# A change to a kernel

A Trainium2 kernel in raw Bass. Each change is traced through the code before it is run; then its result is given, and at the end why.

## The inputs

From the reference program:

~~~python
kernel_name = 'mk_conv_preact_d2_conv_nchw512_r2_f55387'
~~~

The reference program's inputs, by name, type and shape:

~~~text
x: float32 [16, 256, 32, 32]
L0_conv_conv_w: float32 [64, 256, 1, 1]
L0_conv_conv_b: float32 [64]
L0_conv_conv_k_w: float32 [1, 2, 1, 1]
L0_conv_conv_k_b: float32 [1]
L0_conv_conv_k2_w: float32 [1, 2, 1, 1]
L0_conv_conv_k2_b: float32 [1]
L0_conv_conv_kernel_w: float32 [25, 1, 1, 1]
L0_conv_conv_kernel_b: float32 [25]
L0_conv_conv_kernel2_w: float32 [9, 1, 1, 1]
L0_conv_conv_kernel2_b: float32 [9]
L0_conv_adap_bias: float32 [64]
L0_conv_atrous_bias: float32 [64]
L0_conv_fuse_w: float32 [256, 128, 1, 1]
L0_conv_fuse_b: float32 [256]
L1_conv_Wq: float32 [256, 256]
L1_conv_Wkv: float32 [512, 256]
L1_conv_Wout_w: float32 [256, 256]
L1_conv_Wout_b: float32 [256]
L1_conv_rel_h: float32 [31, 16]
L1_conv_rel_w: float32 [31, 16]
~~~

## The kernel

This version passes the check below.

~~~python
from contextlib import ExitStack
import numpy as np
import concourse.bass as bass
from concourse import mybir
F32 = mybir.dt.float32
BF16 = mybir.dt.bfloat16
ALU = mybir.AluOpType
ACT = mybir.ActivationFunctionType
AX = mybir.AxisListType
N, C, H, W = 16, 256, 32, 32
HW = H * W
HALF = HW // 2
NC2 = C // 128
CM = 64
GROUP = 8
EPS = 1e-5
BATCH = 4
BATCHES = N // BATCH
PAIRS = N // 2
PITCH = W + 2
PLANE = (H // 2 + 1) * PITCH
RING = 12
CG, NG = 8, 8
DX = 5
SLOTS = 2 * DX
KP = SLOTS * CG
PASSES = 3
KINDS = 4
TERMS = PASSES * KINDS
SPAN = (H // 2 + 2) * PITCH
RUN = SPAN - 2
GSET = 4 * SPAN
GRING, WRING = 3, 3
QUAD = 32
WSET = PASSES * 4 * QUAD
VALS = 2 * 4 * TERMS
WIN = 16
KEYS = WIN * WIN
IN0, IN1 = 8, 24
CHAINS = ((0, 1, 2, 3), (4, 5, 6, 7), (8, 9, 10, 11), (12, 13), (14,), (15,))
CHAIN_OF = {n: b for b, images in enumerate(CHAINS) for n in images}
EARLY = 3
LATE_AT = 3
BY_VECTOR = ((N - 2, 1), (N - 1, 1))
STATS = [4 * (n + 1) for n in range(N - 2)] + [4 * N - 6, 4 * N - 4]
CONST = 128 + 8 + 8
LOADC = 256 + 80 + 8
def build(nc, x, first, loads, fusion, tables, wkv, wout_t, out):
    with ExitStack() as ctx:
        def sb(name, shape, dt=F32):
            return ctx.enter_context(nc.sbuf_tensor(name, shape, dt))
        def pb(name, size):
            return ctx.enter_context(nc.psum_tensor(name, [128, size], F32))
        def sem(name):
            return ctx.enter_context(nc.semaphore(name))
        xs = sb("xs", [128, N * NC2 * HW])
        fc = sb("fc", [128, 2 + RING * PLANE + PITCH + 2])
        gs = sb("gs", [128, GRING * GSET])
        wd = sb("wd", [128, WRING * WSET])
        y = sb("y", [128, HW])
        cst = sb("cst", [128, CONST])
        used = [2 * GSET]
        def early(*shape):
            size = int(np.prod(shape))
            used[0] += size
            ap = gs[:, used[0] - size:used[0]]
            names = "abcde"[:len(shape)]
            return ap.rearrange(f"p ({' '.join(names)}) -> p {' '.join(names)}", **dict(zip(names, shape)))
        wv, wot, ldc, tm, gx = early(512), early(512), early(LOADC), early(5 * 2 * TERMS), early(NG * N)
        bst, sq = early(BATCH, NC2, 2, 6), early(BATCHES * 4)
        gmean, gneg, gvar, rstd, cenx = (early(BATCHES, BATCH, NC2) for _ in range(5))
        gm, gmr = early(NC2, N), early(BATCHES, NC2, BATCH)
        gmat, eye, sel, gmask = cst[:, 0:128], cst[0:KP, 128:136], ldc[0:CM, 256:336], ldc[0:CM, 336:344]
        cw = ldc[:, 0:256].rearrange("p (c m) -> p c m", c=NC2)
        cb, yb, fb, wb, own, other = (cst[:, a:b] for a, b in (
            (136, 137), (137, 138), (138, 140), (140, 142), (142, 143), (143, 144)))
        fw = sb("fw", [128, 2 * C])
        wk, bk, mix_a, mix_c, mix_d = (tm[0:KP, 2 * TERMS * i:2 * TERMS * (i + 1)] for i in range(5))
        awq = sb("awq", [128, 2 * TERMS])
        cwq = sb("cwq", [128, 2 * TERMS])
        dtq = sb("dtq", [128, 2 * TERMS])
        dall = sb("dall", [128, VALS])
        vals = sb("vals", [128, 2 * VALS])
        gr = sb("gr", [128, NG * N])
        gsum = sb("gsum", [128, NG])
        nwb1 = sb("nwb1", [128, NC2])
        nwb2 = sb("nwb2", [128, NC2])
        wbk = sb("wbk", [128, NC2])
        mv = sb("mv", [128, N, NC2, 2])
        fbias = sb("fbias", [128, N])
        acc = sb("acc", [128, N, NC2, 2])
        blk = sb("blk", [128, N * NC2, 3, 3])
        minus_half = sb("minus_half", [128, NC2 * BATCH])
        b6 = sb("b6", [128, 2, 2, 6])
        mvl = sb("mvl", [128, 2, 2])
        at = sb("at", [128, NC2 * C])
        chain = [sb(f"chain{b}", [128, 216]) for b in range(2)]
        def part(b, o, size):
            return chain[b % 2][:, o:o + size]
        cmean, cneg, cvar, crstd, cshift = ([part(b, 8 * i, 8) for b in range(2)] for i in range(5))
        wrow, wsum, cen, gnw, vec = ([part(b, o, n) for b in range(2)]
                                     for o, n in ((40, 48), (88, 32), (120, 32), (152, 32), (184, 32)))
        wlate = sb("wlate", [128, NC2 * BATCH * CM])
        wsc = [t.rearrange("p (c j m) -> p c j m", c=NC2, j=BATCH)
               for t in (y[:, 0:512], y[:, 512:1024], y[:, 0:512], wlate[:, :])]
        junkl = [wd[:, 512 * b:512 * (b + 1)].bitcast(BF16) for b in range(2)]
        junk = sb("junk", [128, HW], BF16)
        py = [pb(f"py{b}", HW) for b in range(2)]
        pf = pb("pf", NC2 * HW)
        s_const = sem("first_constants_loaded")
        s_fw = sem("fusion_weights_loaded")
        s_tm = sem("tap_tables_loaded")
        s_x = [sem(f"x_loaded{n}") for n in range(N + 1)]
        s_attw = sem("attention_weights_loaded")
        s_gs = [sem(f"shifted_copies_loaded{b}") for b in range(GRING)]
        s_dve = sem("dve_step")
        s_pool = sem("pool_step")
        s_half = sem("minus_half_ready")
        s_bias = sem("statistic_biases_ready")
        s_zero = sem("pads_zeroed")
        s_gin = sem("channel_stats_ready")
        s_xs = sem("x_sums_ready")
        s_gout = sem("group_stats_done")
        s_var = sem("variance_ready")
        s_rstd = sem("rstd_ready")
        s_gmr = sem("shift_ready")
        s_wsc = sem("scaled_weights_ready")
        s_pbias = sem("shift_product_done")
        s_fbias = sem("f_bias_ready")
        s_fmm = sem("f_products_done")
        s_fev = sem("f_stored")
        s_gm = sem("pixel_means_ready")
        s_ybias = sem("fusion_bias_product_done")
        s_fb = sem("fusion_bias_ready")
        s_gmm = sem("g_product_done")
        s_gx = sem("g_spread")
        s_rep = sem("g_copied_to_slots")
        s_gall = sem("g_and_d_ready")
        s_wd0 = sem("first_weights_ready")
        s_wd = sem("weights_ready")
        s_taps = sem("taps_done")
        s_ya = sem("first_half_stored")
        s_y = sem("y_ready")
        s_fuse = sem("fusion_done")
        s_res = sem("x1_part_ready")
        s_stat = sem("x1_statistic_done")
        s_statd = sem("x1_statistic_done_by_vector")
        s_blk = sem("block_sums_ready")
        s_atm = sem("attention_product_done")
        s_at = sem("attention_matrix_ready")
        s_grp = sem("x1_group_sums_done")
        s_cvar = sem("x1_variance_ready")
        s_gnw = sem("window_means_ready")
        s_att = sem("inner_vectors_done")
        s_vec = sem("inner_vectors_stored")
        s_inner = sem("inner_blocks_added")
        s_innerd = sem("inner_blocks_added_by_vector")
        s_store = sem("stored")
        def x1(n, c):
            return xs[:, (n * NC2 + c) * HW:(n * NC2 + c + 1) * HW]
        def image(ap):
            return ap.rearrange("p (r c) -> p r c", c=W)
        def channel_values(t):
            return t.rearrange("p (s j q o) -> p s j q o", s=2, j=PASSES, q=4)
        def table(t, s):
            return t[0:KP, TERMS * s:TERMS * (s + 1)].rearrange("p (j o) -> p j o", j=PASSES).unsqueeze(2).to_broadcast(
                [KP, PASSES, 4, KINDS])
        def per_group(ap):
            return ap.unsqueeze(1).unsqueeze(3).to_broadcast([KP, PASSES, 4, KINDS])
        def g_of(n, s):
            return per_group(gr[0:KP, 4 * N * s + n:4 * N * (s + 1):N])
        def diagonals(h, j0, j1):
            return wd[0:KP, h % WRING * WSET + 128 * j0:h % WRING * WSET + 128 * j1].rearrange("p (t m) -> p t m", m=CG)
        def spread(v, h, j0, j1):
            o = 4 * TERMS * (h % 2)
            return v[:, o + 16 * j0:o + 16 * j1].unsqueeze(2).to_broadcast([KP, 16 * (j1 - j0), CG])
        def eyes(j0, j1):
            return eye.unsqueeze(1).to_broadcast([KP, 16 * (j1 - j0), CG])
        def by_parity(ap):
            return ap.rearrange("p (a t w) -> p t a w", t=2, w=W)
        GSUMS, SHIFT, GPIX, GREP, YBIAS = 0, HALF, 3 * HALF, 3 * HALF + 32, 3 * HALF + 160
        def small(b):
            if b >= EARLY:
                return py[(b - EARLY) % 2][:, 0:HALF]
            return py[CHAINS[b][-1] % 2][:, 0:HALF]
        def products(b):
            if b >= EARLY:
                return py[(b - EARLY) % 2][:, HALF:HW]
            return py[(CHAINS[b][-1] + 1) % 2][:, 0:HALF]
        def quad(r):
            return slice(QUAD * r, QUAD * (r + 1))
        LO, HI = slice(0, 64), slice(64, 128)
        x_v = x.rearrange("n (c p) h w -> p (n c) (h w)", p=128)
        out_v = out.rearrange("n (c p) h w -> p (n c) (h w)", p=128)
        def add_inner(engine, n):
            b = CHAIN_OF[n]
            size = len(CHAINS[b])
            v = vec[b % 2][:, 0:8 * size].rearrange("p (c j w) -> p c j w", c=NC2, j=size)
            j = n - CHAINS[b][0]
            for c in range(NC2):
                img = image(x1(n, c))
                for k in range(2):
                    rows = img[:, IN0 + 8 * k:IN0 + 8 * k + 8, IN0:IN1].rearrange("p r (b c) -> p r b c", b=2)
                    vecs = v[:, c, j, 2 * k:2 * k + 2].unsqueeze(1).unsqueeze(3)
                    ins = engine.tensor_tensor(rows, rows, vecs.to_broadcast([128, 8, 2, 8]), ALU.add)
            return ins
        block = ctx.enter_context(nc.Block())
        @block.sync
        def _(sp):
            sp.dma_start(wv.rearrange("p (k c) -> p k c", k=2),
                         wkv[C:2 * C, :].rearrange("(k p) c -> p k c", p=128)).then_inc(s_attw, 16)
            sp.dma_start(wot.rearrange("p (k o) -> p k o", k=2),
                         wout_t.rearrange("(k p) o -> p k o", p=128)).then_inc(s_attw, 16)
            for n in range(N - 1):
                sp.dma_start(xs[:, n * NC2 * HW:(n + 1) * NC2 * HW].rearrange("p (c f) -> p c f", c=NC2),
                             x_v[:, n * NC2:(n + 1) * NC2, :]).then_inc(s_x[n], 16)
            for c in range(NC2):
                sp.dma_start(x1(N - 1, c), x_v[:, (N - 1) * NC2 + c, :]).then_inc(s_x[N - 1 + c], 16)
            sp.wait_ge(s_zero, 3)
            def copies(h):
                n, part_ = h // 2, h % 2
                sp.wait_ge(s_fev, n + 1)
                if h == 2:
                    sp.wait_ge(s_rep, 1)
                    sp.wait_ge(s_wsc, BATCHES)
                if h >= GRING:
                    sp.wait_ge(s_taps, h - GRING + 1)
                for q in range(4):
                    rows = fc[4 * part_ + q:128:NG, n % RING * PLANE:n % RING * PLANE + RUN]
                    step = rows.ap[0][0]
                    src = bass.AP(rows.tensor, rows.offset, [[step, 2 * CG], [1, DX], [1, RUN]])
                    o = h % GRING * GSET + q * SPAN
                    sp.dma_start(gs[0:KP, o:o + RUN], src).then_inc(s_gs[h % GRING], 16)
            def store_rows(n, r0, r1):
                src = xs[:, n * NC2 * HW:(n + 1) * NC2 * HW].rearrange("p (c f) -> p c f", c=NC2)
                sp.dma_start(out_v[:, n * NC2:(n + 1) * NC2, r0 * W:r1 * W],
                             src[:, :, r0 * W:r1 * W]).then_inc(s_store, 16)
            def outer(n):
                sp.wait_ge(s_res, 4 * n + 4)
                store_rows(n, 0, IN0)
                store_rows(n, IN1, H)
            def inner(n):
                if n < N - 2:
                    sp.wait_ge(s_inner, n + 1)
                else:
                    sp.wait_ge(s_innerd, n - (N - 3))
                store_rows(n, IN0, IN1)
            copies(0)
            copies(1)
            sp.dma_start(fw[:, :], fusion).then_inc(s_fw, 16)
            for n in range(1, N):
                copies(2 * n)
                copies(2 * n + 1)
                if n >= 3:
                    outer(n - 3)
                for b, images in enumerate(CHAINS):
                    if n - images[-1] in (5, 6):
                        for m in images[2 * (n - images[-1] - 5):][:2]:
                            inner(m)
            for n in range(N - 3, N):
                outer(n)
            for m in range(CHAINS[2][0], N):
                inner(m)
            sp.wait_ge(s_store, 16 * 3 * N)
        @block.gpsimd
        def _(pool):
            steps = [0]
            def link(ins):
                steps[0] += 1
                ins.then_inc(s_pool, 1)
                pool.wait_ge(s_pool, steps[0])
            pool.memset(minus_half[:, :], -0.5).then_inc(s_half, 1)
            pool.memset(fc[:, 0:2 + RING * PLANE].rearrange("p (r c) -> p r c", c=2)[:, 0::PITCH // 2, :],
                        0.0).then_inc(s_zero, 1)
            pool.memset(fc[:, 2:2 + RING * PLANE].rearrange("p (i f) -> p i f", i=RING)[:, :, 0:W], 0.0).then_inc(s_zero, 1)
            pool.memset(fc[:, 2 + RING * PLANE:], 0.0).then_inc(s_zero, 1)
            pool.wait_ge(s_half, 1)
            pool.wait_ge(s_const, 32)
            for k in range(BATCHES):
                pool.wait_ge(s_var, k + 1)
                pool.tensor_tensor(rstd[:, k].rearrange("p j c -> p (j c)"), gvar[:, k].rearrange("p j c -> p (j c)"),
                                   minus_half[:, :], ALU.pow).then_inc(s_rstd, 1)
                pool.wait_ge(s_rstd, k + 1)
                pool.tensor_tensor(gmr[:, k].rearrange("p c j -> p j c"), gmean[:, k], rstd[:, k],
                                   ALU.mult).then_inc(s_gmr, 1)
                if k == 2:
                    pool.wait_ge(s_fmm, BATCH)
                pool.tensor_tensor(wsc[k], cw[:, :, 0:CM].unsqueeze(2).to_broadcast([128, NC2, BATCH, CM]),
                                   rstd[:, k].rearrange("p j c -> p c j").unsqueeze(3).to_broadcast(
                                       [128, NC2, BATCH, CM]), ALU.mult).then_inc(s_wsc, 1)
            pool.wait_ge(s_gall, 1)
            def weights(n):
                if n == 2:
                    pool.wait_ge(s_wd0, 3)
                v = vals[0:KP, VALS * (n % 2):VALS * (n % 2 + 1)]
                for s in range(2):
                    ins = pool.tensor_tensor(channel_values(v)[:, s], table(awq, s), g_of(n, s), ALU.mult)
                link(ins)
                link(pool.tensor_tensor(v, v, dall[0:KP, :], ALU.add))
                link(pool.tensor_scalar(v, v, 0.0, None, ALU.max))
                for h in (2 * n, 2 * n + 1):
                    if h >= WRING:
                        pool.wait_ge(s_taps, h - WRING + 1)
                    pool.tensor_tensor(diagonals(h, 0, PASSES), spread(v, h, 0, PASSES), eyes(0, PASSES),
                                       ALU.mult).then_inc(s_wd, 1)
            def window_means(b):
                images = CHAINS[b]
                size = len(images)
                jc = NC2 * size
                blocks = blk[:, NC2 * images[0]:NC2 * (images[-1] + 1)]
                rows = wrow[b % 2][:, 0:6 * jc].rearrange("p (m a b) -> p m a b", a=2, b=3)
                sums = wsum[b % 2][:, 0:4 * jc].rearrange("p (m a b) -> p m a b", a=2, b=2)
                shift = cshift[b % 2][:, 0:jc]
                cens = cen[b % 2][:, 0:4 * jc]
                pool.wait_ge(s_cvar, b + 1)
                pool.tensor_tensor(crstd[b % 2][:, 0:jc], cvar[b % 2][:, 0:jc], minus_half[:, 0:jc], ALU.pow)
                pool.tensor_tensor(shift.rearrange("p (j c) -> p j c", c=NC2),
                                   cmean[b % 2][:, 0:jc].rearrange("p (j c) -> p j c", c=NC2),
                                   wbk[:, :].unsqueeze(1).to_broadcast([128, size, NC2]), ALU.add)
                pool.wait_ge(s_blk, images[-1] + 1)
                link(pool.tensor_tensor(rows, blocks[:, :, 0:2, :], blocks[:, :, 1:3, :], ALU.add))
                link(pool.tensor_tensor(sums, rows[:, :, :, 0:2], rows[:, :, :, 1:3], ALU.add))
                link(pool.tensor_tensor(cens.rearrange("p (m w) -> p m w", w=4),
                                        wsum[b % 2][:, 0:4 * jc].rearrange("p (m w) -> p m w", w=4),
                                        shift.unsqueeze(2).to_broadcast([128, jc, 4]), ALU.subtract))
                pool.tensor_tensor(gnw[b % 2][:, 0:4 * jc].rearrange("p (c j w) -> p j c w", c=NC2, j=size),
                                   cens.rearrange("p (j c w) -> p j c w", c=NC2, j=size),
                                   crstd[b % 2][:, 0:jc].rearrange("p (j c) -> p j c", c=NC2).unsqueeze(3).to_broadcast(
                                       [128, size, NC2, 4]), ALU.mult).then_inc(s_gnw, 1)
            def inner(n):
                pool.wait_ge(s_vec, CHAIN_OF[n] + 1)
                add_inner(pool, n).then_inc(s_inner, 1)
            weights(1)
            for p in range(1, N):
                if p + 1 < N:
                    weights(p + 1)
                for b, images in enumerate(CHAINS[:EARLY]):
                    if images[-1] + 3 == p:
                        window_means(b)
                    if p - images[-1] in (4, 5):
                        for n in images[2 * (p - images[-1] - 4):][:2]:
                            inner(n)
            inner(CHAINS[EARLY][0] - 2)
            window_means(EARLY)
            inner(CHAINS[EARLY][0] - 1)
            for n in CHAINS[EARLY]:
                inner(n)
            window_means(EARLY + 1)
            window_means(EARLY + 2)
        @block.scalar
        def _(act):
            act.dma_start(cst[:, :], first).then_inc(s_const, 16)
            act.dma_start(ldc, loads).then_inc(s_const, 16)
            act.dma_start(tm[0:KP], tables).then_inc(s_tm, 16)
            sums = [0]
            def x_sum(n, c):
                act.wait_ge(s_x[n + c] if n == N - 1 else s_x[n], 16)
                for e, (func, scale) in enumerate(((ACT.Copy, 1.0 / HW), (ACT.Square, HW ** -0.5))):
                    m = sums[0]
                    sums[0] += 1
                    if m >= 2:
                        act.wait_ge(s_xs, m - 1)
                    act.activation(junkl[m % 2], x1(n, c), func, scale=scale,
                                   accum_out=mv[:, n, c, e:e + 1]).then_inc(s_xs, 1)
            def f_bias(k):
                act.wait_ge(s_pbias, k + 1)
                act.activation(fbias[:, BATCH * k:BATCH * (k + 1)], pf[:, SHIFT + BATCH * k:SHIFT + BATCH * (k + 1)],
                               ACT.Identity, scale=-1.0, bias=cb).then_inc(s_fbias, 1)
            def store_f(k, j):
                n = BATCH * k + j
                src = (pf[:, 0:HW] if k == BATCHES - 1 else py[j // 2][:, :])[:, j % 2 * HALF:(j % 2 + 1) * HALF]
                act.wait_ge(s_fmm, n + 1)
                act.wait_ge(s_fbias, k + 1)
                o = 2 + n % RING * PLANE + PITCH
                dst = fc[:, o:o + PLANE - PITCH].rearrange("p (r c) -> p r c", c=PITCH)[:, :, 0:W]
                act.activation(dst, image(src), ACT.Relu, bias=fbias[:, n:n + 1]).then_inc(s_fev, 1)
            act.wait_ge(s_const, 32)
            act.wait_ge(s_zero, 3)
            for k in range(BATCHES):
                if k == 1:
                    act.wait_ge(s_atm, 1)
                    act.activation(at[:, :], pf[:, HW:HW + NC2 * C], ACT.Copy).then_inc(s_at, 1)
                x_sum(BATCH * k + 1, 0)
                x_sum(BATCH * k + 1, 1)
                if k == BATCHES - 1:
                    x_sum(N - 1, 0)
                if k:
                    f_bias(k - 1)
                    for j in range(BATCH):
                        store_f(k - 1, j)
                if k < BATCHES - 1:
                    x_sum(BATCH * k + 3, 0)
            f_bias(BATCHES - 1)
            def store_first(n):
                act.wait_ge(s_taps, 2 * n + 1)
                if n:
                    act.wait_ge(s_fuse, 4 * n)
                for t, mine in enumerate((own, other)):
                    act.activation(y[:, t * HALF:(t + 1) * HALF], py[n % 2][:, 0:HALF], ACT.Copy,
                                   scale=mine).then_inc(s_ya, 1)
            def late_f(first_):
                for h in range(2 * first_, 2 * first_ + 4):
                    act.wait_ge(s_gs[h % GRING], 64 * (h // GRING + 1))
                for j in range(first_, first_ + 2):
                    store_f(BATCHES - 1, j)
            stats = [0]
            def statistics(n, c):
                act.wait_ge(s_res, 4 * n + 2 * c + 2)
                for e, (func, scale, bias) in enumerate(((ACT.Identity, KEYS / HW, nwb1),
                                                         (ACT.Square, KEYS * HW ** -0.5, nwb2))):
                    m = stats[0]
                    stats[0] += 1
                    if m:
                        act.wait_ge(s_stat, m)
                    act.activation(junk[:, :], x1(n, c), func, scale=scale, bias=bias[:, c:c + 1],
                                   accum_out=acc[:, n, c, e:e + 1]).then_inc(s_stat, 1)
            act.wait_ge(s_bias, 1)
            for n in range(N):
                if n == LATE_AT + 1:
                    late_f(2)
                store_first(n)
                if n == 0:
                    late_f(0)
                if n >= 1:
                    for c in range(NC2):
                        if (n - 1, c) not in BY_VECTOR:
                            statistics(n - 1, c)
            statistics(N - 1, 0)
        @block.vector
        def _(dve):
            steps = [0]
            def link(ins):
                steps[0] += 1
                ins.then_inc(s_dve, 1)
                dve.wait_ge(s_dve, steps[0])
            def x_stats(n, cs):
                for c in cs:
                    dve.wait_ge(s_x[n + c] if n == N - 1 else s_x[n], 16)
                    for h in range(2):
                        ins = dve.bn_stats(bst[:, n % BATCH, c, h, :], x1(n, c)[:, h * HALF:(h + 1) * HALF])
                link(ins)
                for c in cs:
                    ins = dve.bn_aggr(mv[:, n, c, :], bst[:, n % BATCH, c, :, :].rearrange("p h s -> p (h s)"))
                link(ins)
            def squares(k):
                m = mv[:, BATCH * k:BATCH * k + 3:2, :, :]
                s = sq[:, 4 * k:4 * k + 4].rearrange("p (j c) -> p j c", c=NC2)
                link(dve.tensor_tensor(s, m[:, :, :, 0], m[:, :, :, 0], ALU.mult))
                dve.tensor_tensor(m[:, :, :, 1], m[:, :, :, 1], s, ALU.add)
            def last_square(k):
                m = mv[:, BATCH * k + 3, 1, :]
                dve.scalar_tensor_tensor(out=m[:, 1:2], in0=m[:, 0:1], scalar=m[:, 0:1], in1=m[:, 1:2],
                                         op0=ALU.mult, op1=ALU.add).then_inc(s_gin, 1)
            def variance(k):
                dve.wait_ge(s_gout, k + 1)
                out2 = pf[:, GSUMS + 16 * k:GSUMS + 16 * (k + 1)].rearrange("p (j c s) -> p j c s", j=BATCH, c=NC2)
                link(dve.tensor_copy(gmean[:, k], out2[:, :, :, 0]))
                link(dve.scalar_tensor_tensor(out=gneg[:, k], in0=gmean[:, k], scalar=-1.0, in1=gmean[:, k],
                                              op0=ALU.mult, op1=ALU.mult))
                dve.scalar_tensor_tensor(out=gvar[:, k], in0=out2[:, :, :, 1], scalar=EPS, in1=gneg[:, k],
                                         op0=ALU.add, op1=ALU.add).then_inc(s_var, 1)
                link(dve.tensor_tensor(cenx[:, k], mv[:, BATCH * k:BATCH * (k + 1), :, 0], gmean[:, k], ALU.subtract))
            def pixel_means(k):
                dve.wait_ge(s_rstd, k + 1)
                dve.tensor_tensor(gm[:, :, BATCH * k:BATCH * (k + 1)].rearrange("p c j -> p j c"), cenx[:, k],
                                  rstd[:, k], ALU.mult).then_inc(s_gm, 1)
            def constants():
                dve.wait_ge(s_tm, 16)
                dve.wait_ge(s_const, 32)
                dve.tensor_scalar(nwb1[:, :], wb, -1.0 * KEYS / HW, None, ALU.mult)
                dve.tensor_scalar(nwb2[:, :], wb, -1.0 * KEYS * HW ** -0.5, None, ALU.mult)
                dve.tensor_scalar(wbk[:, :], wb, float(KEYS), None, ALU.mult).then_inc(s_bias, 1)
                dt = dtq[0:KP, :]
                dve.tensor_tensor(awq[0:KP, :], wk, mix_a, ALU.mult)
                dve.scalar_tensor_tensor(out=cwq[0:KP, :], in0=wk, scalar=1.0 / N, in1=mix_c, op0=ALU.mult, op1=ALU.mult)
                link(dve.tensor_tensor(dt, mix_a, mix_c, ALU.add))
                link(dve.tensor_tensor(dt, dt, bk, ALU.mult))
                dve.tensor_tensor(dt, dt, mix_d, ALU.add)
                link(dve.tensor_tensor(fb, fb, wb, ALU.add))
            for k in range(BATCHES):
                x_stats(BATCH * k, (0, 1))
                if k:
                    variance(k - 1)
                x_stats(BATCH * k + 2, (0, 1))
                if k:
                    pixel_means(k - 1)
                squares(k)
                x_stats(BATCH * k + 3, (1,))
                last_square(k)
                if k == 0:
                    constants()
            variance(BATCHES - 1)
            pixel_means(BATCHES - 1)
            dve.wait_ge(s_gmm, 1)
            dve.scalar_tensor_tensor(out=gx[0:CM].rearrange("p (g n) -> p g n", g=NG),
                                     in0=pf[0:CM, GPIX:GPIX + N].unsqueeze(1).to_broadcast([CM, NG, N]),
                                     scalar=cb[0:CM, :], in1=gmask.unsqueeze(2).to_broadcast([CM, NG, N]),
                                     op0=ALU.add, op1=ALU.mult).then_inc(s_gx, 1)
            dve.wait_ge(s_rep, 1)
            link(dve.tensor_scalar(gr[0:KP, :], pf[0:KP, GREP:GREP + NG * N], 0.0, None, ALU.max))
            v0 = vals[0:KP, 0:VALS]
            da = dall[0:KP, :]
            vs, ds = channel_values(v0), channel_values(da)
            dve.tensor_tensor(vs[:, 0], table(awq, 0), g_of(0, 0), ALU.mult)
            link(dve.reduce_sum(gsum[0:KP, :], gr[0:KP, :].rearrange("p (g n) -> p g n", g=NG), AX.X))
            dve.tensor_tensor(vs[:, 1], table(awq, 1), g_of(0, 1), ALU.mult)
            for s in range(2):
                ins = dve.tensor_tensor(ds[:, s], table(cwq, s), per_group(gsum[0:KP, 4 * s:4 * s + 4]), ALU.mult)
            link(ins)
            for s in range(2):
                ins = dve.tensor_tensor(ds[:, s], ds[:, s], table(dtq, s), ALU.add)
            ins.then_inc(s_gall, 1)
            dve.wait_ge(s_gall, 1)
            link(dve.tensor_tensor(v0, v0, da, ALU.add))
            for h, j0, j1 in ((0, 0, 1), (0, 1, PASSES), (1, 0, PASSES)):
                dve.scalar_tensor_tensor(out=diagonals(h, j0, j1), in0=spread(v0, h, j0, j1), scalar=0.0,
                                         in1=eyes(j0, j1), op0=ALU.max, op1=ALU.mult).then_inc(s_wd0, 1)
            def residual(n):
                for c in range(NC2):
                    rows = by_parity(x1(n, c))
                    for t in range(2):
                        bank = 2 * c + t
                        dve.wait_ge(s_fuse, 4 * n + bank + 1)
                        dve.scalar_tensor_tensor(out=rows[:, t], in0=image(pf[:, bank * HALF:(bank + 1) * HALF]),
                                                 scalar=fb[:, c:c + 1], in1=rows[:, t], op0=ALU.add,
                                                 op1=ALU.add).then_inc(s_res, 1)
            def merge(n):
                dve.wait_ge(s_taps, 2 * n + 2)
                for t, mine in enumerate((other, own)):
                    half = y[:, t * HALF:(t + 1) * HALF]
                    dve.wait_ge(s_ya, 2 * n + t + 1)
                    dve.scalar_tensor_tensor(out=half, in0=py[n % 2][:, HALF:HW], scalar=mine, in1=half,
                                             op0=ALU.mult, op1=ALU.add).then_inc(s_y, 1)
            def block_sums(n, cs=(0, 1)):
                dve.wait_ge(s_res, 4 * n + 4)
                for c in cs:
                    v = image(x1(n, c))[:, 4:28, 4:28]
                    for a in range(3):
                        ins = dve.reduce_sum(blk[:, n * NC2 + c, a, :],
                                             v[:, 8 * a:8 * a + 8, :].rearrange("p r (b c) -> p b r c", b=3), AX.XY)
                if 1 in cs:
                    ins.then_inc(s_blk, 1)
            def statistics(n, c):
                k = BY_VECTOR.index((n, c))
                dve.wait_ge(s_res, 4 * n + 2 * c + 2)
                for h in range(2):
                    ins = dve.bn_stats(b6[:, k, h, :], x1(n, c)[:, h * HALF:(h + 1) * HALF])
                link(ins)
                link(dve.bn_aggr(mvl[:, k, :], b6[:, k, :, :].rearrange("p h s -> p (h s)")))
                a = acc[:, n, c, :]
                link(dve.tensor_scalar(a[:, 0:1], mvl[:, k, 0:1], float(KEYS), wbk[:, c:c + 1], ALU.mult, ALU.subtract))
                link(dve.tensor_scalar(mvl[:, k, 1:2], mvl[:, k, 1:2], float(KEYS * KEYS), None, ALU.mult))
                dve.scalar_tensor_tensor(out=a[:, 1:2], in0=a[:, 0:1], scalar=a[:, 0:1], in1=mvl[:, k, 1:2],
                                         op0=ALU.mult, op1=ALU.add).then_inc(s_statd, 1)
            def group_variance(b):
                jc = NC2 * len(CHAINS[b])
                sums = small(b)
                dve.wait_ge(s_grp, b + 1)
                if b >= 2:
                    dve.wait_ge(s_inner, CHAINS[b - 2][-1] + 1)
                link(dve.tensor_copy(cmean[b % 2][:, 0:jc], sums[:, 0:2 * jc:2]))
                link(dve.scalar_tensor_tensor(out=cneg[b % 2][:, 0:jc], in0=cmean[b % 2][:, 0:jc], scalar=-1.0,
                                              in1=cmean[b % 2][:, 0:jc], op0=ALU.mult, op1=ALU.mult))
                dve.scalar_tensor_tensor(out=cvar[b % 2][:, 0:jc], in0=sums[:, 1:2 * jc:2], scalar=EPS * KEYS * KEYS,
                                         in1=cneg[b % 2][:, 0:jc], op0=ALU.add, op1=ALU.add).then_inc(s_cvar, 1)
            def inner_vectors(b):
                size = 8 * len(CHAINS[b])
                dve.wait_ge(s_att, b + 1)
                dve.tensor_copy(vec[b % 2][:, 0:size], products(b)[:, 0:size]).then_inc(s_vec, 1)
            merge(0)
            dve.wait_ge(s_ybias, 1)
            dve.tensor_tensor(fb, pf[:, YBIAS:YBIAS + NC2], fb, ALU.add).then_inc(s_fb, 1)
            dve.wait_ge(s_fb, 1)
            for n in range(N):
                for b, images in enumerate(CHAINS[:EARLY]):
                    if images[-1] + 2 == n:
                        group_variance(b)
                    if images[-1] + 3 == n:
                        inner_vectors(b)
                if n == N - 1:
                    group_variance(EARLY)
                    statistics(N - 2, 1)
                residual(n)
                if n < N - 1:
                    merge(n + 1)
                    block_sums(n)
            inner_vectors(EARLY)
            statistics(N - 1, 1)
            group_variance(EARLY + 1)
            block_sums(N - 1, (0,))
            inner_vectors(EARLY + 1)
            block_sums(N - 1, (1,))
            group_variance(EARLY + 2)
            dve.wait_ge(s_vec, EARLY + 2)
            add_inner(dve, N - 2).then_inc(s_innerd, 1)
            inner_vectors(EARLY + 2)
            dve.wait_ge(s_vec, EARLY + 3)
            add_inner(dve, N - 1).then_inc(s_innerd, 1)
        @block.tensor
        def _(pe):
            pe.wait_ge(s_const, 32)
            def groups(k):
                pe.wait_ge(s_gin, k + 1)
                pe.wait_ge(s_xs, 6 * (k + 1))
                pe.matmul(pf[:, GSUMS + 16 * k:GSUMS + 16 * (k + 1)], gmat, mv[:, BATCH * k:BATCH * (k + 1)].rearrange("p j c s -> p (j c s)"),
                          start=True, stop=True).then_inc(s_gout, 1)
            def shifts(k):
                pe.wait_ge(s_gmr, k + 1)
                if k:
                    pe.wait_ge(s_fbias, k)
                for c in range(NC2):
                    mm = pe.matmul(pf[:, SHIFT + BATCH * k:SHIFT + BATCH * (k + 1)], cw[:, c, :], gmr[:, k, c, :],
                                   start=(c == 0), stop=(c == NC2 - 1))
                mm.then_inc(s_pbias, 1)
            def f_image(k, j, dst):
                pe.wait_ge(s_wsc, k + 1)
                for c in range(NC2):
                    for t, parts in enumerate((LO, HI)):
                        mm = pe.matmul(dst[parts, :], wsc[k][:, c, j, :], by_parity(x1(BATCH * k + j, c))[:, t],
                                       start=(c == 0), stop=(c == NC2 - 1))
                mm.then_inc(s_fmm, 1)
            def f_early(k, j):
                if k:
                    pe.wait_ge(s_fev, BATCH * (k - 1) + j + 1)
                f_image(k, j, py[j // 2][:, j % 2 * HALF:(j % 2 + 1) * HALF])
            def f_late(j):
                f_image(BATCHES - 1, j, pf[:, j % 2 * HALF:(j % 2 + 1) * HALF])
            def attention_matrix(c):
                for e in range(NC2):
                    mm = pe.matmul(pf[:, HW + C * c:HW + C * (c + 1)], wv[:, C * e + 128 * c:C * e + 128 * (c + 1)],
                                   wot[:, C * e:C * (e + 1)], start=(e == 0), stop=(e == NC2 - 1))
                return mm
            pe.wait_ge(s_attw, 32)
            attention_matrix(0)
            attention_matrix(1).then_inc(s_atm, 1)
            groups(0)
            shifts(0)
            for j in range(BATCH):
                f_early(0, j)
            groups(1)
            shifts(1)
            for j in range(BATCH):
                f_early(1, j)
            groups(2)
            shifts(2)
            f_early(2, 0)
            f_early(2, 1)
            groups(3)
            f_early(2, 2)
            f_early(2, 3)
            pe.wait_ge(s_gm, BATCHES)
            for c in range(NC2):
                mm = pe.matmul(pf[0:CM, GPIX:GPIX + N], cw[:, c, 0:CM], gm[:, c, :], start=(c == 0), stop=(c == NC2 - 1))
            mm.then_inc(s_gmm, 1)
            shifts(3)
            pe.wait_ge(s_gx, 1)
            pe.matmul(pf[0:KP, GREP:GREP + NG * N], sel, gx[0:CM], start=True, stop=True).then_inc(s_rep, 1)
            def round_(n, s, j):
                h = 2 * n + s
                for q in range(4):
                    w0 = h % WRING * WSET + (4 * j + q) * QUAD
                    g0 = h % GRING * GSET + q * SPAN + j * PITCH
                    rows = gs[0:KP, g0:g0 + (H // 2) * PITCH].rearrange("p (r c) -> p r c", c=PITCH)[:, :, 0:W]
                    mm = pe.matmul(py[n % 2][quad(q), s * HALF:(s + 1) * HALF], wd[0:KP, w0:w0 + QUAD], rows,
                                   start=(j == 0), stop=(j == PASSES - 1))
                return mm
            def taps(n, s):
                h = 2 * n + s
                pe.wait_ge(s_gs[h % GRING], 64 * (h // GRING + 1))
                if n:
                    pe.wait_ge(s_wd, h - 1)
                for j in range(PASSES):
                    if n == 0 and s == 0 and j < 2:
                        pe.wait_ge(s_wd0, j + 1)
                    if n == 0 and s == 1 and j == 0:
                        pe.wait_ge(s_wd0, 3)
                    mm = round_(n, s, j)
                mm.then_inc(s_taps, 1)
            def fuse(n):
                pe.wait_ge(s_y, 2 * n + 2)
                if n == 0:
                    pe.wait_ge(s_at, 1)
                    pe.wait_ge(s_fb, 1)
                    pe.wait_ge(s_fev, N - 2)
                if n == LATE_AT:
                    pe.wait_ge(s_fev, N)
                for c in range(NC2):
                    for t in range(2):
                        bank = 2 * c + t
                        if n:
                            pe.wait_ge(s_res, 4 * (n - 1) + bank + 1)
                        pe.matmul(pf[:, bank * HALF:(bank + 1) * HALF],
                                  fw[:, t * C + 128 * c:t * C + 128 * (c + 1)],
                                  y[:, t * HALF:(t + 1) * HALF], start=True, stop=True).then_inc(s_fuse, 1)
            def group_product(b):
                first_, size = CHAINS[b][0], len(CHAINS[b])
                pe.wait_ge(s_stat, STATS[CHAINS[b][-1]])
                pe.matmul(small(b)[:, 0:4 * size], gmat, acc[:, first_:first_ + size].rearrange("p j c s -> p (j c s)"),
                          start=True, stop=True).then_inc(s_grp, 1)
            def attention(b):
                size = 4 * len(CHAINS[b])
                pe.wait_ge(s_gnw, b + 1)
                for o in range(NC2):
                    for c in range(NC2):
                        mm = pe.matmul(products(b)[:, size * o:size * (o + 1)],
                                       at[:, C * c + 128 * o:C * c + 128 * (o + 1)],
                                       gnw[b % 2][:, size * c:size * (c + 1)], start=(c == 0), stop=(c == NC2 - 1))
                mm.then_inc(s_att, 1)
            for n in range(N):
                if n == 0:
                    pe.wait_ge(s_fev, 9)
                elif n == 1:
                    pe.wait_ge(s_fev, 11)
                else:
                    pe.wait_ge(s_ya, 2 * (n - 1))
                for b, images in enumerate(CHAINS[:EARLY]):
                    if images[-1] + 4 == n:
                        pe.wait_ge(s_cvar, b + 1)
                    if images[-1] + 5 == n:
                        pe.wait_ge(s_vec, b + 1)
                taps(n, 0)
                if n == 0:
                    pe.wait_ge(s_fw, 16)
                    for c in range(NC2):
                        mm = pe.matmul(pf[:, YBIAS + c:YBIAS + c + 1], fw[:, 128 * c:128 * (c + 1)], yb,
                                       start=True, stop=True)
                    mm.then_inc(s_ybias, 1)
                    f_late(0)
                    pe.wait_ge(s_fbias, BATCHES)
                    f_late(1)
                    pe.wait_ge(s_fev, 10)
                else:
                    for b, images in enumerate(CHAINS[:EARLY]):
                        if images[-1] + 3 == n:
                            pe.wait_ge(s_ya, 2 * n)
                            group_product(b)
                        if images[-1] + 4 == n:
                            pe.wait_ge(s_ya, 2 * n)
                            attention(b)
                    fuse(n - 1)
                if n == 1:
                    pe.wait_ge(s_fev, 12)
                elif n >= 2:
                    pe.wait_ge(s_y, 2 * (n - 1))
                taps(n, 1)
                if n == LATE_AT:
                    pe.wait_ge(s_res, 4 * (n - 1) + 2)
                    f_late(2)
                    f_late(3)
            pe.wait_ge(s_vec, EARLY)
            group_product(EARLY)
            fuse(N - 1)
            attention(EARLY)
            pe.wait_ge(s_statd, 1)
            group_product(EARLY + 1)
            attention(EARLY + 1)
            pe.wait_ge(s_statd, 2)
            group_product(EARLY + 2)
            attention(EARLY + 2)
def kernel(**inputs):
    import concourse.bacc as bacc
    from concourse.bass_utils import run_bass_kernel_spmd as run
    a = {k: np.ascontiguousarray(v) for k, v in inputs.items()}
    taps1, taps2 = a["L0_conv_conv_kernel_w"].reshape(-1), a["L0_conv_conv_kernel2_w"].reshape(-1)
    bias1, bias2 = a["L0_conv_conv_kernel_b"], a["L0_conv_conv_kernel2_b"]
    mix1 = np.concatenate([a["L0_conv_conv_k_w"].reshape(-1), a["L0_conv_conv_k_b"]])
    mix2 = np.concatenate([a["L0_conv_conv_k2_w"].reshape(-1), a["L0_conv_conv_k2_b"]])
    tables = np.zeros((2, CG, DX, 5, 2, PASSES, 2, 2), np.float32)
    for rho in range(2):
        for dx in range(-2, 3):
            for s in range(2):
                for j in range(PASSES):
                    for b in range(2):
                        dy = rho - 2 + 2 * j - (b ^ s)
                        for kind, (w, bias, mix) in enumerate(((taps1, bias1, mix1), (taps2, bias2, mix2))):
                            if abs(dy) > 2 or kind and (dy % 2 or dx % 2):
                                continue
                            t = (dy + 2) // 2 * 3 + (dx + 2) // 2 if kind else (dy + 2) * 5 + dx + 2
                            for i, v in enumerate((w[t], bias[t], *mix)):
                                tables[rho, :, dx + 2, i, s, j, b, kind] = v
    channel = np.arange(128)
    group_mean = (channel[:, None] // GROUP == channel[None, :] // GROUP).astype(np.float32) / GROUP
    slot_c = np.arange(KP) // DX % CG
    fmap = np.arange(CM)
    sel = np.zeros((128, KP), np.float32)
    sel[:CM] = fmap[:, None] // NG == slot_c[None, :]
    gmask = np.zeros((128, NG), np.float32)
    gmask[:CM] = fmap[:, None] % NG == np.arange(NG)[None, :]
    eye = np.zeros((128, CG), np.float32)
    eye[:KP] = slot_c[:, None] == np.arange(CG)[None, :]
    q, b, kind, c = np.unravel_index(channel, (4, 2, 2, CG))
    order = [CM * kind + NG * c + 4 * (b ^ t) + q for t in range(2)]
    masks = np.stack([b == 0, b == 1], 1).astype(np.float32)
    cw_t = a["L0_conv_conv_w"].reshape(CM, C).T.reshape(NC2, 128, CM).transpose(1, 0, 2)
    cw_2 = np.concatenate([cw_t, cw_t], 2).reshape(128, 256)
    fw_t = a["L0_conv_fuse_w"].reshape(C, 2 * CM).T
    conv_b = a["L0_conv_conv_b"].reshape(CM, 1)
    y_bias = np.concatenate([a["L0_conv_adap_bias"], a["L0_conv_atrous_bias"]])[order[0]].reshape(2 * CM, 1)
    fuse_b = a["L0_conv_fuse_b"].reshape(NC2, 128).T
    wout_b = a["L1_conv_Wout_b"].reshape(NC2, 128).T
    arrays = {
        "x": a["x"],
        "first": np.concatenate([group_mean, eye, np.concatenate([conv_b, conv_b], 0), y_bias, fuse_b,
                                 wout_b, masks], 1),
        "loads": np.concatenate([cw_2, sel, gmask], 1),
        "fusion": np.concatenate([fw_t[order[0]], fw_t[order[1]]], 1),
        "tables": tables.reshape(KP, 5 * 2 * TERMS),
        "wkv": a["L1_conv_Wkv"],
        "wout_t": a["L1_conv_Wout_w"].T,
    }
    arrays = {k + "_dram": np.ascontiguousarray(v) for k, v in arrays.items()}
    nc = bacc.Bacc("TRN2", target_bir_lowering=False, num_devices=1)
    args = [nc.dram_tensor(k, v.shape, mybir.dt.from_np(v.dtype), kind="ExternalInput").ap()
            for k, v in arrays.items()]
    out = nc.dram_tensor("out_dram", (N, C, H, W), F32, kind="ExternalOutput").ap()
    build(nc, *args, out)
    return run(nc, [arrays], core_ids=[0]).results[0]["out_dram"]
~~~

## The check

Each version is built for the chip and then run in the instruction-level simulator with its race detector on. The run must end, and the outputs must be finite and agree with the reference within bounds. A version can fail by a data race, a semaphore race, a deadlock, NaN or inf, wrong values, a read of memory that it has not written, or a refusal by the build. The simulator fills memory that was never written with NaN and refuses most reads of bytes that still belong to an earlier tile.

## Change 1, to the kernel above

~~~diff
--- before.py
+++ after.py
@@ -376,20 +376,32 @@
                 act.activation(dst, image(src), ACT.Relu, bias=fbias[:, n:n + 1]).then_inc(s_fev, 1)
             act.wait_ge(s_const, 32)
             act.wait_ge(s_zero, 3)
-            for k in range(BATCHES):
-                if k == 1:
-                    act.wait_ge(s_atm, 1)
-                    act.activation(at[:, :], pf[:, HW:HW + NC2 * C], ACT.Copy).then_inc(s_at, 1)
-                x_sum(BATCH * k + 1, 0)
-                x_sum(BATCH * k + 1, 1)
-                if k == BATCHES - 1:
-                    x_sum(N - 1, 0)
-                if k:
-                    f_bias(k - 1)
-                    for j in range(BATCH):
-                        store_f(k - 1, j)
-                if k < BATCHES - 1:
-                    x_sum(BATCH * k + 3, 0)
+            def x_sums(n):
+                x_sum(n, 0)
+                x_sum(n, 1)
+            x_sums(1)
+            x_sum(3, 0)
+            act.wait_ge(s_atm, 1)
+            act.activation(at[:, :], pf[:, HW:HW + NC2 * C], ACT.Copy).then_inc(s_at, 1)
+            x_sums(5)
+            x_sum(7, 0)
+            f_bias(0)
+            store_f(0, 0)
+            store_f(0, 1)
+            x_sums(9)
+            x_sum(11, 0)
+            store_f(0, 2)
+            store_f(0, 3)
+            f_bias(1)
+            store_f(1, 0)
+            store_f(1, 1)
+            x_sums(13)
+            store_f(1, 2)
+            x_sum(15, 0)
+            store_f(1, 3)
+            f_bias(2)
+            for j in range(BATCH):
+                store_f(2, j)
             f_bias(BATCHES - 1)
             def store_first(n):
                 act.wait_ge(s_taps, 2 * n + 1)
@@ -635,13 +647,17 @@
             attention_matrix(1).then_inc(s_atm, 1)
             groups(0)
             shifts(0)
-            for j in range(BATCH):
-                f_early(0, j)
+            f_early(0, 0)
+            f_early(0, 1)
             groups(1)
+            f_early(0, 2)
+            f_early(0, 3)
             shifts(1)
-            for j in range(BATCH):
-                f_early(1, j)
+            f_early(1, 0)
+            f_early(1, 1)
             groups(2)
+            f_early(1, 2)
+            f_early(1, 3)
             shifts(2)
             f_early(2, 0)
             f_early(2, 1)
~~~

### Trace

1. The diff, hunk by hunk.
 - Scalar queue: the `for k in range(BATCHES)` loop is unrolled around a helper `x_sums(n)`. It touches `s_xs`, `s_at`, `s_fbias`, `s_fev`, junk halves in `wd`, columns of `mv` and `fbias`, and `fc`. Batch 0's stores 2 and 3 now follow the sums of images 9 and 11. The sums of 13 and 15 move up between batch 1's stores.
 - Tensor queue: `groups(1)` moves between `f_early(0, 1)` and `f_early(0, 2)`, and `groups(2)` between `f_early(1, 1)` and `f_early(1, 2)`. `shifts(1)` and `shifts(2)` still follow their whole previous batch. This touches `pf` banks 0 and 1, the four `py` banks, `s_gout`, `s_pbias` and `s_fmm`.

2. Are all sums still made, and do the counts match? Old order: (1,0) (1,1) (3,0) | (5,0) (5,1) (7,0) | (9,0) (9,1) (11,0) | (13,0) (13,1) (15,0). The new order of sums is identical, with `x_sum(15, 0)` last. Each sum adds 2 to `s_xs`, so the batch thresholds `6 * (k + 1)` = 6, 12, 18, 24 still fall after batches 0, 1, 2, 3. `x_sum(15, 0)` waits on `s_x[15]`, which is the half c=0. The junk guard `s_xs >= m - 1` uses a running counter and does not depend on the surrounding code.

3. Stores: the list is (0,0) (0,1) (0,2) (0,3) (1,0) (1,1) (1,2) (1,3), then j = 0..3 of batch 2, so n runs 0..11 without a gap. `s_fev` reaches n+1 exactly with image n, as `copies`, `f_early` and the later waits for 9 to 12 require. Each `f_bias(k)` precedes its own batch's stores: f_bias(0) before n=0, f_bias(1) before n=4, f_bias(2) before n=8. `act.wait_ge(s_fbias, k + 1)` in `store_f` covers the same-engine read of `fbias`; for n=2 it is already met by the first increment, the one wanted.

4. Deadlock, run by hand. PE: `groups(0)` needs `s_gin` 1 and `s_xs` 6, both reached without PE beyond the attention product. `shifts(0)` needs `s_gmr` 1: variance(0) on `s_gout` 1, then Pool. DVE does variance(0) after x_stats(4), which needs only a load. f(0,0) and f(0,1) need `s_wsc` 1 and give `s_fmm` 1, 2.
 ACT meanwhile has issued sums to `s_xs` 12 and the `at` copy (`s_atm` 1 comes from the first PE matmuls). It then does `f_bias(0)` on `s_pbias` 1 and stores n=0, 1 on `s_fmm` 1, 2. Nothing here needs groups(1).

5. `groups(1)` needs `s_gin` 2 and `s_xs` 12. ACT reaches 12 before its first wait on `s_pbias`, so no cycle. `s_gin` 2 is `last_square(1)`, behind `variance(0)` and `pixel_means(0)`, which need `s_gout` 1 and `s_rstd` 1. PE then issues f(0,2) and f(0,3) for `s_fmm` 3, 4. ACT, after `s_xs` 18, stores n=2, 3.
 Does the early placement of the sums of 9 and 11 block? They wait for image loads and ACT's own earlier sums, and SP issues all image loads before `copies(0)`.

6. `shifts(1)` needs `s_gmr` 2 (variance(1) on `s_gout` 2) and `s_fbias` 1, met. `f_bias(1)` waits `s_pbias` 2. f(1,0) and f(1,1) need `s_wsc` 2 and `s_fev` 1, 2, met, giving `s_fmm` 5, 6 for stores n=4, 5. `groups(2)` needs `s_xs` 18, reached before store n=2, and `s_gin` 3, whose DVE predecessors need `s_gout` 2 and `s_rstd` 2. f(1,2) and f(1,3) need `s_fev` 3, 4: both precede f_bias(1) on ACT. Then `s_fmm` 7, 8 release stores n=6, 7.

7. `shifts(2)` needs `s_fbias` 2 and `s_gmr` 3. Pool computes `gmr` for k=2 before its `pool.wait_ge(s_fmm, BATCH)`, and that value 4 is f(0,3) anyway. f(2,0) and f(2,1) need `s_wsc` 3 and `s_fev` 5, 6. `groups(3)` needs `s_xs` 24, which ACT gives before store n=7 and f_bias(2). f(2,2) and f(2,3) need `s_fev` 7, 8. Then `s_gm` 4 leads to `shifts(3)` on `s_fbias` 3, and `f_bias(3)` follows the batch 2 stores. The chain ends without a cycle.

8. PSUM bank 0 of `pf`: does an earlier `groups(1)` meet DVE's read of batch 0's sums? `variance(0)` stands before `last_square(1)` in the strictly FIFO Vector queue. Its PSUM reads sit before a `link` wait whose instruction is later still, and `last_square(1)` gives the `s_gin` 2 that PE waits for. The same holds for `groups(2)` behind variance(1). Bank closed by `pe.wait_ge(s_gin, k + 1)`.

9. Bank 1 (`SHIFT` = 512): `shifts(k)` writes, `f_bias(k-1)` reads. `pe.wait_ge(s_fbias, k)` separates them. Groups write bank 0 only, so they cannot collide with a pending f_bias read. The `at` copy reads bank 2, which none of the moved matmuls writes.

10. `py` banks: image j uses bank j of the four. Could f(1,0) hit bank 0 of `py[0]` while ACT still reads there? `f_early` waits `s_fev >= 4*(k-1)+j+1`: 1 for f(1,0), 4 for f(1,3), 5 for f(2,0). Each is the last reader of that bank. `groups` between two f products touches another tensor, and accumulation groups each start and stop within their own function. The Trainium skill's PSUM page says `first_mm` clears bits over the bank and the quadrants written. LO and HI are different quadrants, so those pairs stay independent.

11. Are image reads by PE still ordered after loads? f(0,j) follows `groups(0)`, f(1,j) follows `groups(1)` and f(2,j) follows `groups(2)`. Each `groups(k)` waits on DVE and ACT results that consumed all four images of its batch, so the loads are covered.

12. Scaled weights: wsc[2] reuses wsc[0]'s columns of `y`. Pool waits `s_fmm` 4. The f order is unchanged, so 4 still means f(0,3) is complete, with matmuls completing in program order. wsc[1] and wsc[3] have their own columns.

13. Junk writes into `wd` against first taps weights: the last sum now comes earlier. DVE's diagonals follow `s_gmm` and `s_rep`, which PE gives after `groups(3)`, hence after `s_xs` 24. `mv` columns written early by sums of 9 to 15 lie outside the slice `BATCH*k:BATCH*(k+1)` any running `groups` reads.
 Third slot of `gs`: `copies(2)` still waits `s_rep` and `s_wsc` 4, behind all readers of the early tables.

14. Semaphores: every touched one keeps a single incrementing engine and the same increment order per name, so no wait gains a second way to be met. No new operand shape or memory appears.

15. Weighing: no fault was found. The riskiest access is the earlier `groups(1)` and `groups(2)` write into `pf` bank 0 beside DVE's variance reads, closed by `pe.wait_ge(s_gin, k + 1)`. The riskiest wait is `s_xs`, met because ACT issues each batch's sums before the stores that depend on that group product. The forecast is that the version passes.

Verdict before the run: it passes the check (chance of passing: 96 in 100).

### Result

The version passed the check. It also gave the right result on a Trainium2 chip.

## Why change 1 passed

A near version deadlocked:

~~~text
DeadlockException: Deadlock detected!
simulate(): machine quiescent with 41 timeline(s) still parked — deadlock:
  core 0 I-1117: parked on SemWait { wait: SyncWait { sync_type: semaphore, id: 131, ant_name: Some("group_stats_done"), wait_mode: sem_ge_imm, wait_value: Some(2), wait_reg: None }, receive_overhead_ns: 7 }
  core 0 I-1655: parked on SemWait { wait: SyncWait { sync_type: semaphore, id: 130, ant_name: Some("x_sums_ready"), wait_mode: sem_ge_imm, wait_value: Some(12), wait_reg: None }, receive_overhead_ns: 29 }
[cut]
~~~

From that version to this one:

~~~diff
--- before.py
+++ after.py
@@ -377,18 +377,30 @@
             act.wait_ge(s_const, 32)
             act.wait_ge(s_zero, 3)
-            for k in range(BATCHES):
-                if k == 1:
-                    act.wait_ge(s_atm, 1)
-                    act.activation(at[:, :], pf[:, HW:HW + NC2 * C], ACT.Copy).then_inc(s_at, 1)
-                x_sum(BATCH * k + 1, 0)
-                x_sum(BATCH * k + 1, 1)
-                if k == BATCHES - 1:
-                    x_sum(N - 1, 0)
-                if k:
-                    f_bias(k - 1)
-                    for j in range(BATCH):
-                        store_f(k - 1, j)
-                if k < BATCHES - 1:
-                    x_sum(BATCH * k + 3, 0)
+            def x_sums(n):
+                x_sum(n, 0)
+                x_sum(n, 1)
+            x_sums(1)
+            x_sum(3, 0)
+            act.wait_ge(s_atm, 1)
+            act.activation(at[:, :], pf[:, HW:HW + NC2 * C], ACT.Copy).then_inc(s_at, 1)
+            x_sums(5)
+            x_sum(7, 0)
+            f_bias(0)
+            store_f(0, 0)
+            store_f(0, 1)
+            x_sums(9)
+            x_sum(11, 0)
+            store_f(0, 2)
+            store_f(0, 3)
+            f_bias(1)
+            store_f(1, 0)
+            store_f(1, 1)
+            x_sums(13)
+            store_f(1, 2)
+            x_sum(15, 0)
+            store_f(1, 3)
+            f_bias(2)
+            for j in range(BATCH):
+                store_f(2, j)
             f_bias(BATCHES - 1)
             def store_first(n):
@@ -638,6 +650,6 @@
             f_early(0, 0)
             f_early(0, 1)
+            groups(1)
             f_early(0, 2)
-            groups(1)
             f_early(0, 3)
             shifts(1)
~~~

The easiest place to break is `pe.wait_ge(s_xs, 6 * (k + 1))` in `groups(1)`, which now stands ahead of `f_early(0, 2)` and `f_early(0, 3)`. It needs 12: two increments for each of (1,0), (1,1), (3,0), (5,0), (5,1), (7,0). Here `x_sum(7, 0)` stands before `f_bias(0)` and every store, so the count reaches 12 without any f product.

The near version kept the old Scalar loop. It made (5,0) and (5,1), a count of 10, then ran `store_f(0, 0)` to `store_f(0, 3)` before `x_sum(7, 0)`. `store_f(0, 3)` needs `s_fmm` 4 from `f_early(0, 3)`, which sat behind `groups(1)`. That closes a cycle.

The message fits: the wait on `x_sums_ready` for 12 is likely the Tensor queue in `groups(1)`, and the wait on `group_stats_done` for 2 is likely `variance(1)`. The kernel before the change had the same Scalar order but issued all four f products before `groups(1)`, so `s_fmm` 4 was available. Moving only the near version's `groups(1)` up, with the old Scalar loop, leaves the cycle by the code (not run). The rule comes from the code's in-order waits, and the message agrees.

The trace in hindsight. The forecast was right. Step 5 decided it: "ACT reaches 12 before its first wait on `s_pbias`, so no cycle". Steps 6 and 7 do the same for 18, reached before store n=2, and 24, reached before store n=7; both recount correctly. The near run bears out the choice in step 15 of `s_xs` as the riskiest wait. The pass settles, for the simulator, the doubts about `pf` bank 0 and the `py` banks, and the chip run gave the right result.

To carry over. When a matmul that waits on another engine's counter is moved ahead of products that engine also consumes, list that engine's instructions in order and check that every increment the wait needs comes before its first wait on a product now issued later.
